# A change to a kernel

A Trainium2 kernel in Tile for eight cores. Each change is traced through the code before it is run; then its result is given, and at the end why.

## The inputs

From the reference program:

~~~python
kernel_name = 'mk_adj_resnorm_d2_adj_r2_97401a'
~~~

The reference program's inputs, by name, type and shape, before any split over the cores:

~~~text
x: bfloat16 [8, 1024, 384]
adj: bfloat16 [8, 1024, 1024]
L0_gnn_Wq: bfloat16 [384, 384]
L0_gnn_Wk: bfloat16 [384, 384]
L0_gnn_Wv: bfloat16 [384, 384]
L0_gnn_bv: bfloat16 [384]
L0_gnn_Wo: bfloat16 [384, 384]
L0_gnn_bo: bfloat16 [384]
L1_gnn_Wq: bfloat16 [384, 384]
L1_gnn_Wk: bfloat16 [384, 384]
L1_gnn_Wv: bfloat16 [384, 384]
L1_gnn_bv: bfloat16 [384]
L1_gnn_Wo: bfloat16 [384, 384]
L1_gnn_bo: bfloat16 [384]
~~~

## The kernel

This version passes the check below.

~~~python
import concourse.bass as bass
from concourse import mybir
from concourse.masks import make_identity
AF = mybir.ActivationFunctionType
OP = mybir.AluOpType
BF = mybir.dt.bfloat16
F32 = mybir.dt.float32
NTOK, D, H = 1024, 384, 12
SCALE = D ** -0.5
EPS = 1e-5
POOL_MUL = (4,)
NP = 16
RANKS = ("core_a", "core_b", "hbm")
def input_shard_spec():
    return {"x": (RANKS, None, None), "adj": (RANKS, None, None)}
def kernel(tc, ins, outs):
    nc = tc.nc
    out = outs[0]
    from contextlib import ExitStack
    with ExitStack() as es:
        cp = es.enter_context(tc.tile_pool(name="const", bufs=1))
        pp = es.enter_context(tc.tile_pool(name="pring", bufs=NP))
        ep = es.enter_context(tc.tile_pool(name="every", bufs=1))
        wp = es.enter_context(tc.tile_pool(name="work", bufs=2))
        ps_s = es.enter_context(tc.tile_pool(name="ps_s", bufs=3, space=bass.MemoryType.PSUM))
        ps_m = es.enter_context(tc.tile_pool(name="ps_m", bufs=1, space=bass.MemoryType.PSUM))
        ps_o = es.enter_context(tc.tile_pool(name="ps_o", bufs=1, space=bass.MemoryType.PSUM))
        xT0 = cp.tile([128, 3, NTOK], BF, name="xT0")
        xT1 = xT0
        xn0 = cp.tile([128, 8, D], BF, name="xn0")
        xn1 = cp.tile([128, 8, D], BF, name="xn1")
        adjT = cp.tile([128, 8, NTOK], BF, name="adjT")
        W = {}
        x = ins["x"]
        adj = ins["adj"]
        for l in range(2):
            for n in ("Wq", "Wk", "Wv", "Wo"):
                W[n, l] = cp.tile([128, 3, D], BF, name=f"{n}{l}")
        def loadw(n, l, lo=0, hi=D):
            nc.sync.dma_start_transpose(out=W[n, l][:, :, lo:hi], in_=ins[f"L{l}_gnn_{n}"][lo:hi, :])
        def loadx(c):
            nc.sync.dma_start_transpose(out=xT0[:, :, c * 512:(c + 1) * 512], in_=x[0, c * 512:(c + 1) * 512, :])
        def loada(c, k0, k1):
            nc.sync.dma_start_transpose(out=adjT[:, k0:k1, c * 512:(c + 1) * 512],
                                        in_=adj[0, c * 512:(c + 1) * 512, k0 * 128:k1 * 128])
        loadw("Wq", 0, 0, 128)
        loadw("Wk", 0, 0, 128)
        loadx(0)
        loada(0, 0, 4)
        loadw("Wv", 0)
        loadx(1)
        loada(0, 4, 8)
        loadw("Wq", 0, 128, 384)
        loadw("Wk", 0, 128, 384)
        loada(1, 0, 8)
        loadw("Wo", 0)
        for n in ("Wq", "Wk", "Wv", "Wo"):
            loadw(n, 1)
        nc.sync.dma_start(out=xn0[:], in_=x[0].rearrange("(a p) d -> p a d", p=128))
        bvt, cpad = {}, {}
        for l in range(2):
            bvt[l] = cp.tile([128, 3], BF, name=f"bv{l}")
            nc.scalar.dma_start(out=bvt[l][:], in_=ins[f"L{l}_gnn_bv"].rearrange("(a p) -> p a", p=128))
        bo = cp.tile([1, 2, D], BF, name="bo")
        for l in range(2):
            nc.scalar.dma_start(out=bo[:, l, :], in_=ins[f"L{l}_gnn_bo"].rearrange("(a p) -> a p", a=1))
        ident = cp.tile([128, 128], BF, name="ident")
        ident2 = cp.tile([128, 128], BF, name="ident2")
        make_identity(nc, ident[:])
        nc.gpsimd.tensor_scalar(ident2[:], ident[:], 2.0, 0.0, OP.mult, OP.add)
        idb = [ident2, ident]
        ones = cp.tile([128, 128], BF, name="ones")
        nc.gpsimd.memset(ones[:], 1.0)
        sel = cp.tile([128, 128], BF, name="sel")
        nc.gpsimd.memset(sel[:], 0.0)
        nc.gpsimd.memset(sel[0:1, :], 1.0)
        half = cp.tile([128, 4], F32, name="half")
        nc.gpsimd.memset(half[:], -0.5)
        for l in range(2):
            cpad[l] = cp.tile([128, D], BF, name=f"cpad{l}")
            nc.gpsimd.memset(cpad[l][:], 0.0)
        qT = cp.tile([128, 3, NTOK], BF, name="qT")
        kT = cp.tile([128, 2, 3, NTOK], BF, name="kT")
        V = cp.tile([128, 2, 8, D], BF, name="V")
        OT = cp.tile([128, 3, NTOK], BF, name="OT")
        E1 = cp.tile([128, 8, NTOK], BF, name="E1")
        E = [adjT, E1]
        mine = xn0
        def on_pe(l, c, g, kt):
            return kt == 0 or (l == 0 and c == 0 and g == 0 and kt < 4)
        def mtile():
            return ps_m.tile([128, 512], F32, name="misc")
        def exp_bias(kt, c):
            cs = slice(c * 512, (c + 1) * 512)
            nc.scalar.activation(E[1][:, kt, cs], adjT[:, kt, cs], AF.Exp)
            nc.vector.tensor_tensor(E[0][:, kt, cs], E[1][:, kt, cs], E[1][:, kt, cs], OP.mult)
        def rowbias(l):
            p = mtile()
            for j in range(3):
                nc.tensor.matmul(p[0:1, 0:D], bvt[l][:, j:j + 1], W["Wo", l][:, j, :], start=(j == 0), stop=(j == 2))
            nc.vector.tensor_tensor(cpad[l][0:1, :], p[0:1, 0:D], bo[0:1, l, :], OP.add)
        def proj(l, xT, wn, g, c, p, act=False):
            for j in range(3):
                nc.tensor.matmul(p, W[wn, l][:, j, g * 128:(g + 1) * 128], xT[:, j, c * 512:(c + 1) * 512],
                                 start=(j == 0), stop=(j == 2))
            if wn == "Wq":
                nc.vector.tensor_scalar_mul(qT[:, g, c * 512:(c + 1) * 512], p, SCALE)
            elif act:
                nc.scalar.copy(kT[:, l, g, c * 512:(c + 1) * 512], p)
            else:
                nc.vector.tensor_copy(kT[:, l, g, c * 512:(c + 1) * 512], p)
        def q_proj(l, xT, g, c):
            provided.add(("q", l, g, c))
            proj(l, xT, "Wq", g, c, mtile()[:])
        def k_proj(l, xT, g, c):
            provided.add(("k", l, g, c))
            proj(l, xT, "Wk", g, c, mtile()[:])
        def v_proj(l, xT, t):
            provided.add(("v", l, t))
            p = mtile()
            for j in range(3):
                nc.tensor.matmul(p[:, 0:D], xT[:, j, t * 128:(t + 1) * 128], W["Wv", l][:, j, :],
                                 start=(j == 0), stop=(j == 2))
            nc.vector.tensor_copy(V[:, l, t, :], p[:, 0:D])
        def scores(l, c, g, kt):
            need(("k", l, g, kt // 4), "scores")
            need(("q", l, g, c), "scores")
            P = pp.tile([128, 4, 512], BF, name="P")
            cs = slice(c * 512, (c + 1) * 512)
            pe = on_pe(l, c, g, kt)
            Ss = []
            for hp in range(2):
                S = ps_s.tile([128, 2, 512], F32, name="S")
                Ss.append(S)
                for i in range(2):
                    r = 32 * (2 * hp + i)
                    nc.tensor.matmul(S[:, i, :], kT[r:r + 32, l, g, kt * 128:(kt + 1) * 128],
                                     qT[r:r + 32, g, cs], start=True, stop=not pe)
            for hp in range(2):
                S = Ss[hp]
                if pe:
                    for i in range(2):
                        nc.tensor.matmul(S[:, i, :], idb[l][:], adjT0[:, cs] if kt == 0 else adjT[:, kt, cs],
                                         start=False, stop=True)
                Ph = P[:, 2 * hp:2 * hp + 2, :]
                nc.scalar.activation(Ph, S[:], AF.Exp)
                if not pe:
                    eng = nc.gpsimd if kt in POOL_MUL and not (c == 1 and g == 2) else nc.vector
                    eng.tensor_tensor(Ph, Ph, E[l][:, kt, cs].unsqueeze(1).broadcast_to([128, 2, 512]), OP.mult)
            return P
        def av(l, g, kt, P, OZ, half, first, last):
            qs = slice(half * 256, (half + 1) * 256)
            for h in range(4):
                hh = 4 * g + h
                nc.tensor.matmul(OZ[32 * h:32 * h + 32, 0:256], V[:, l, kt, hh * 32:hh * 32 + 32], P[:, h, qs],
                                 start=first, stop=False, skip_group_check=True)
            for h in range(4):
                nc.tensor.matmul(OZ[32 * h:32 * h + 32, 256:512], ones[:, 0:32], P[:, h, qs],
                                 start=False, stop=last, skip_group_check=True)
        def normalize(c, g, half, OZ):
            T1 = wp.tile([128, 256], F32, name="T1")
            R = wp.tile([128, 8], F32, name="R")
            T2 = wp.tile([128, 256], F32, name="T2")
            Os = wp.tile([128, 256], F32, name="Os")
            nc.vector.transpose(T1[:], OZ[:, 256:512])
            nc.vector.tensor_copy(Os[:], OZ[:, 0:256])
            nc.vector.reciprocal(R[:], T1[:].rearrange("p (b k) -> p b k", k=32)[:, :, 0])
            nc.vector.transpose(T2[:], R[:].unsqueeze(2).broadcast_to([128, 8, 32]))
            q0 = c * 512 + half * 256
            nc.vector.tensor_tensor(OT[:, g, q0:q0 + 256], Os[:], T2[:], OP.mult)
        KT_AV = [kt for kt in range(8) if kt not in POOL_MUL] + list(POOL_MUL)
        done = {}
        avq = []
        open_ = {}
        closed = {}
        bgq = []
        state = dict(step=0)
        held = {}
        def add_av(l, c, stream):
            for g in range(3):
                if g in stream:
                    avq.extend((l, c, g, kt, (0, 1)) for kt in KT_AV)
                else:
                    avq.extend((l, c, g, kt, (h,)) for h in range(2) for kt in KT_AV)
        def emit_av(cap, lag):
            n = 0
            while avq and n < cap:
                l, c, g, kt, halves = avq[0]
                if lag and state["step"] < state.get("hold", 0):
                    break
                if (l, c, g, kt) not in done or state["step"] - done[l, c, g, kt][1] < (min(lag, 2) if len(halves) == 2 else lag):
                    break
                first, last = kt == KT_AV[0], kt == KT_AV[-1]
                if first and n and len(halves) == 1:
                    break
                if ("v", l, kt) not in provided:
                    if lag:
                        break
                    need(("v", l, kt), "av")
                avq.pop(0)
                P = done[l, c, g, kt][0]
                for h in halves:
                    if first:
                        open_[l, c, g, h] = (ps_m if len(halves) == 2 and h == 1 else ps_o).tile(
                            [128, 512], F32, name="misc" if len(halves) == 2 and h == 1 else "OZ")
                    if len(halves) == 2:
                        held[l, c, g] = not last
                    av(l, g, kt, P, open_[l, c, g, h], h, first, last)
                    n += 1
                    if last:
                        normalize(c, g, h, open_.pop((l, c, g, h)))
                        closed[l, c, g, h] = state["step"]
                if last and len(halves) == 1:
                    state["hold"] = state["step"] + 1
                    break
        provided = set()
        def need(key, why):
            while key not in provided:
                if any(held.values()) or not bgq[0][0](force=True):
                    emit_av(1, 0)
                else:
                    print("forced", key, why, state["step"], bgq[0][2] if len(bgq[0]) > 2 else "")
                    bgq.pop(0)[1]()
        def emit_bg(k):
            while bgq and k > 0 and bgq[0][0]() and not any(held.values()):
                bgq.pop(0)[1]()
                k -= 1
        def steps(l, c, order, cap=3, lag=3, bg=1):
            for n, (g, kt) in enumerate(order):
                done[l, c, g, kt] = (scores(l, c, g, kt), state["step"])
                state["step"] += 1
                emit_av(cap, lag)
                emit_bg(bg(n) if callable(bg) else bg)
        def chunk_done(l, c):
            return lambda force=False: all(closed.get((l, c, g, h), 1 << 30) + (0 if force else 1 if (l, c) == (0, 1) else 2) <= state["step"] for g in range(3) for h in range(2))
        ysb = {}
        def finish_mm(l, tt):
            p = mtile()
            y = p[:, 0:D]
            ts_ = slice(tt * 128, (tt + 1) * 128)
            for g in range(3):
                nc.tensor.matmul(y, OT[:, g, ts_], W["Wo", l][:, g, :], start=(g == 0), stop=False)
            nc.tensor.matmul(y, sel[:], cpad[l][:], start=False, stop=True)
            ys = wp.tile([128, D], F32, name="ys")
            nc.vector.tensor_tensor(ys[:], y, (xn0 if l == 0 else xn1)[:, tt, :], OP.add)
            return ys
        def finish(l, tt, dst):
            ys = finish_mm(l, tt)
            st = wp.tile([128, 6], F32, name="st")
            mv = wp.tile([128, 2], F32, name="mv")
            rs = wp.tile([128, 1], F32, name="rs")
            ve = wp.tile([128, 1], F32, name="ve")
            nc.vector.bn_stats(st[:], ys[:])
            nc.vector.bn_aggr(mv[:], st[:])
            nc.vector.tensor_scalar_add(ve[:], mv[:, 1:2], EPS)
            nc.gpsimd.tensor_tensor(rs[:], ve[:], half[:, 0:1], OP.pow)
            nc.vector.tensor_scalar(dst[:, tt, :], ys[:], mv[:, 0:1], rs[:], OP.subtract, OP.mult)
        def to_xT(tt):
            pb = mtile()[:].bitcast(BF)
            for i in range(2):
                for j in range(3):
                    nc.tensor.transpose(pb[:, (2 * j + i) * 128:(2 * j + i + 1) * 128],
                                        xn1[:, tt + i, j * 128:(j + 1) * 128], ident[:])
            nc.vector.tensor_copy(xT1[:, :, tt * 128:(tt + 2) * 128],
                                  pb[:, 0:2 * D].rearrange("p (j k) -> p j k", j=3))
        def close0(c):
            cond = chunk_done(0, c)
            fs = [lambda t=t: finish(0, 4 * c + t, xn1) for t in range(3)]
            fs.append(lambda: to_xT(4 * c))
            fs.append(lambda: finish(0, 4 * c + 3, xn1))
            fs.append(lambda: None)
            fs.append(lambda: to_xT(4 * c + 2))
            fs += [lambda g=g: k_proj(1, xT1, g, c) for g in range(2)]
            fs += [lambda t=t: v_proj(1, xT1, 4 * c + t) for t in range(4)]
            fs += [lambda: k_proj(1, xT1, 2, c)]
            fs += [lambda g=g: q_proj(1, xT1, g, c) for g in range(3)]
            bgq.extend((cond, f) for f in fs)
        coll = {}
        def send(i):
            ev = ep.tile([128, 8, 2 * D], BF, name="every")
            stk = ExitStack()
            cc = stk.enter_context(tc.collective(replica_groups=[list(range(8))], shared_outs=[ev[:]], sems=1))
            (recv,) = cc.sems
            cc.remote_dma_broadcast_einops(ev[:], mine[:, 2 * i:2 * i + 2, :].rearrange("p t d -> p (t d)"),
                                           remote_sem=recv, repeat="R p f -> S p R f")
            coll[i] = (ev, stk, cc, recv)
        def store(i):
            ev, stk, cc, recv = coll.pop(i)
            cc.wait_inc(recv, 16, acquire=[ev[:]])
            stk.close()
            for r in range(8):
                eng = nc.sync if (r % 2 == 0 or i < 2) else nc.scalar
                eng.dma_start(out=out[r, i * 256:(i + 1) * 256, :].rearrange("(t p) d -> p t d", p=128),
                              in_=ev[:, r, :].rearrange("p (t d) -> p t d", t=2))
        ORD0 = [(g, kt) for g in range(3) for kt in range(8)]
        ORD1 = ([(0, kt) for kt in range(4)] + [(1, kt) for kt in range(4)] + [(0, kt) for kt in range(4, 8)]
                + [(1, kt) for kt in range(4, 8)] + [(2, kt) for kt in range(8)])
        always = lambda force=False: True
        adjT0 = adjT[:, 0, :]
        for l in range(2):
            for c in range(2):
                add_av(l, c, () if (l, c) == (1, 0) else (2,))
        with tc.manual_schedule(engines={mybir.EngineType.PE}):
            provided.update([("q", 0, 0, 0), ("k", 0, 0, 0)])
            p0 = ps_s.tile([128, 2, 512], F32, name="S")
            proj(0, xT0, "Wq", 0, 0, p0[:, 0, :])
            proj(0, xT0, "Wk", 0, 0, p0[:, 1, :], act=True)
            for kt in range(4, 8):
                exp_bias(kt, 0)
            bgq.extend((always, f) for f in
                       [lambda: k_proj(0, xT0, 0, 1)] + [lambda t=t: v_proj(0, xT0, t) for t in range(8)])
            for g in (1, 2):
                bgq.append((always, lambda g=g: k_proj(0, xT0, g, 0)))
                bgq.append((always, lambda g=g: q_proj(0, xT0, g, 0)))
                bgq.append((always, lambda g=g: k_proj(0, xT0, g, 1)))
                if g == 1:
                    bgq.extend((always, lambda kt=kt: exp_bias(kt, 0)) for kt in range(1, 4))
            bgq.extend((always, lambda g=g: q_proj(0, xT0, g, 1)) for g in range(3))
            bgq.extend((always, lambda l=l: rowbias(l)) for l in range(2))
            bgq.extend((always, lambda kt=kt: exp_bias(kt, 1)) for kt in range(1, 8))
            steps(0, 0, ORD0, bg=lambda n: 2)
            close0(0)
            steps(0, 1, ORD0, bg=lambda n: 1)
            assert not bgq
            close0(1)
            steps(1, 0, ORD1, bg=lambda n: 1)
            assert not bgq
            cond = chunk_done(1, 0)
            bgq.extend((cond, lambda t=t: finish(1, t, mine)) for t in range(4))
            bgq.append((cond, lambda: send(0)))
            bgq.extend([(cond, lambda: None)] * 5)
            bgq.append((cond, lambda: store(0)))
            bgq.append((cond, lambda: send(1)))
            steps(1, 1, ORD0)
            while avq:
                emit_av(99, 0)
            state["step"] += 2
            emit_bg(99)
            assert not avq and not bgq
            store(1)
            for i in (2, 3):
                finish(1, 2 * i, mine)
                finish(1, 2 * i + 1, mine)
                send(i)
                store(i)
~~~

## The check

Each version is built for the chip and then run in the instruction-level simulator with its race detector on. The run must end, and the outputs must be finite and agree with the reference within bounds. A version can fail by a data race, a semaphore race, a deadlock, NaN or inf, wrong values, a read of memory that it has not written, or a refusal by the build. The simulator fills memory that was never written with NaN and refuses most reads of bytes that still belong to an earlier tile. Tile gives a tile its slot at its first write; tiles of one tag take their slots in the order in which the code first writes them, while other ready work may be reordered; a deadlock over slots is found when the kernel is built.

## Change 1, to the kernel above

~~~diff
--- before.py
+++ after.py
@@ -1,4 +1,5 @@
 import concourse.bass as bass
+import numpy as np
 from concourse import mybir
 from concourse.masks import make_identity
 AF = mybir.ActivationFunctionType
@@ -8,6 +9,7 @@
 NTOK, D, H = 1024, 384, 12
 SCALE = D ** -0.5
 EPS = 1e-5
+R_LO, R_HI, E_LO, E_HI, F_TOL = 1e-30, 1e12, 2.1e-9, 4.8e8, 2.0
 POOL_MUL = (4,)
 NP = 16
 RANKS = ("core_a", "core_b", "hbm")
@@ -27,7 +29,8 @@
         ps_o = es.enter_context(tc.tile_pool(name="ps_o", bufs=1, space=bass.MemoryType.PSUM))
         xT0 = cp.tile([128, 3, NTOK], BF, name="xT0")
         xT1 = xT0
-        xn0 = cp.tile([128, 8, D], BF, name="xn0")
+        xn0f = cp.tile([128, 8 * D + 2], BF, name="xn0")
+        xn0 = xn0f[:, 0:8 * D].rearrange("p (a d) -> p a d", a=8)
         xn1 = cp.tile([128, 8, D], BF, name="xn1")
         adjT = cp.tile([128, 8, NTOK], BF, name="adjT")
         W = {}
@@ -56,7 +59,7 @@
         loadw("Wo", 0)
         for n in ("Wq", "Wk", "Wv", "Wo"):
             loadw(n, 1)
-        nc.sync.dma_start(out=xn0[:], in_=x[0].rearrange("(a p) d -> p a d", p=128))
+        nc.sync.dma_start(out=xn0, in_=x[0].rearrange("(a p) d -> p a d", p=128))
         bvt, cpad = {}, {}
         for l in range(2):
             bvt[l] = cp.tile([128, 3], BF, name=f"bv{l}")
@@ -74,6 +77,15 @@
         sel = cp.tile([128, 128], BF, name="sel")
         nc.gpsimd.memset(sel[:], 0.0)
         nc.gpsimd.memset(sel[0:1, :], 1.0)
+        par = np.zeros((128, 32), np.float32)
+        par[:, 0] = 1.0
+        for j in range(1, 16):
+            par[:, j] = [1.0 - 2.0 * (bin(p & j).count("1") % 2) for p in range(128)]
+        zw = cp.tile([128, 32], BF, name="zw")
+        nc.gpsimd.dma_start(out=zw[:], in_=nc.inline_tensor(par, name="parities")[:])
+        R_all = cp.tile([128, 24, 8], F32, name="R_all")
+        F_all = cp.tile([128, 24, 8], F32, name="F_all")
+        E_ext = cp.tile([128, 2, 512], BF, name="E_ext")
         half = cp.tile([128, 4], F32, name="half")
         nc.gpsimd.memset(half[:], -0.5)
         for l in range(2):
@@ -155,19 +167,41 @@
                 nc.tensor.matmul(OZ[32 * h:32 * h + 32, 0:256], V[:, l, kt, hh * 32:hh * 32 + 32], P[:, h, qs],
                                  start=first, stop=False, skip_group_check=True)
             for h in range(4):
-                nc.tensor.matmul(OZ[32 * h:32 * h + 32, 256:512], ones[:, 0:32], P[:, h, qs],
+                nc.tensor.matmul(OZ[32 * h:32 * h + 32, 256:512], zw[:], P[:, h, qs],
                                  start=False, stop=last, skip_group_check=True)
-        def normalize(c, g, half, OZ):
+        def normalize(l, c, g, half, OZ):
+            n = ((l * 2 + c) * 3 + g) * 2 + half
+            R = R_all[:, n, :]
             T1 = wp.tile([128, 256], F32, name="T1")
-            R = wp.tile([128, 8], F32, name="R")
             T2 = wp.tile([128, 256], F32, name="T2")
             Os = wp.tile([128, 256], F32, name="Os")
             nc.vector.transpose(T1[:], OZ[:, 256:512])
             nc.vector.tensor_copy(Os[:], OZ[:, 0:256])
-            nc.vector.reciprocal(R[:], T1[:].rearrange("p (b k) -> p b k", k=32)[:, :, 0])
-            nc.vector.transpose(T2[:], R[:].unsqueeze(2).broadcast_to([128, 8, 32]))
+            T1v = T1[:].rearrange("p (b k) -> p b k", k=32)
+            nc.vector.reciprocal(R, T1v[:, :, 0])
+            nc.vector.transpose(T2[:], R.unsqueeze(2).broadcast_to([128, 8, 32]))
             q0 = c * 512 + half * 256
             nc.vector.tensor_tensor(OT[:, g, q0:q0 + 256], Os[:], T2[:], OP.mult)
+            nc.vector.tensor_reduce(F_all[:, n, :], T1v[:, :, 1:16], mybir.AxisListType.X, OP.max,
+                                    apply_absolute_value=True)
+        def extremes(kt, c, i):
+            ev_, op = E1[:, kt, c * 512:(c + 1) * 512], (OP.min, OP.max)[i]
+            nc.gpsimd.tensor_tensor(E_ext[:, i, :], E1[:, 1, 0:512] if (kt, c) == (1, 1) else E_ext[:, i, :], ev_, op)
+        def verdict():
+            ok = wp.tile([128, 24, 8], F32, name="ok")
+            ok2 = wp.tile([128, 2], F32, name="ok2")
+            m = wp.tile([128, 2], F32, name="okm")
+            V_ = nc.vector
+            V_.tensor_reduce(ok2[:, 0:1], E_ext[:, 0, :], mybir.AxisListType.X, OP.min)
+            V_.tensor_reduce(ok2[:, 1:2], E_ext[:, 1, :], mybir.AxisListType.X, OP.max)
+            V_.tensor_scalar(m[:, 0:1], ok2[:, 0:1], E_LO, None, OP.is_gt)
+            V_.scalar_tensor_tensor(m[:, 0:1], ok2[:, 1:2], E_HI, m[:, 0:1], OP.is_lt, OP.mult)
+            V_.tensor_scalar(ok[:], R_all[:], R_LO, None, OP.is_gt)
+            V_.scalar_tensor_tensor(ok[:], R_all[:], R_HI, ok[:], OP.is_lt, OP.mult)
+            V_.scalar_tensor_tensor(ok[:], F_all[:], F_TOL, ok[:], OP.is_gt, OP.mult)
+            V_.tensor_reduce(m[:, 1:2], ok[:].rearrange("p a b -> p (a b)"), mybir.AxisListType.X, OP.min)
+            V_.tensor_tensor(xn0f[:, 8 * D:8 * D + 1], m[:, 0:1], m[:, 1:2], OP.mult)
+            V_.tensor_copy(xn0f[:, 8 * D + 1:8 * D + 2], m[:, 1:2])
         KT_AV = [kt for kt in range(8) if kt not in POOL_MUL] + list(POOL_MUL)
         done = {}
         avq = []
@@ -208,12 +242,14 @@
                     av(l, g, kt, P, open_[l, c, g, h], h, first, last)
                     n += 1
                     if last:
-                        normalize(c, g, h, open_.pop((l, c, g, h)))
+                        normalize(l, c, g, h, open_.pop((l, c, g, h)))
                         closed[l, c, g, h] = state["step"]
                 if last and len(halves) == 1:
                     state["hold"] = state["step"] + 1
                     break
         provided = set()
+        poolq = [lambda a=(kt, c, i): extremes(*a) for kt in range(1, 8) for c in range(2) for i in range(2)
+                 if (kt, c) != (1, 0)]
         def need(key, why):
             while key not in provided:
                 if any(held.values()) or not bgq[0][0](force=True):
@@ -231,21 +267,26 @@
                 state["step"] += 1
                 emit_av(cap, lag)
                 emit_bg(bg(n) if callable(bg) else bg)
+                if (l, c) == (0, 1) and poolq:
+                    poolq.pop(0)()
         def chunk_done(l, c):
             return lambda force=False: all(closed.get((l, c, g, h), 1 << 30) + (0 if force else 1 if (l, c) == (0, 1) else 2) <= state["step"] for g in range(3) for h in range(2))
         ysb = {}
-        def finish_mm(l, tt):
+        def finish_mm(l, tt, careful=False):
             p = mtile()
             y = p[:, 0:D]
             ts_ = slice(tt * 128, (tt + 1) * 128)
             for g in range(3):
                 nc.tensor.matmul(y, OT[:, g, ts_], W["Wo", l][:, g, :], start=(g == 0), stop=False)
-            nc.tensor.matmul(y, sel[:], cpad[l][:], start=False, stop=True)
+            if careful:
+                nc.tensor.matmul(y, ones[0:1, :], bo[0:1, l, :], start=False, stop=True)
+            else:
+                nc.tensor.matmul(y, sel[:], cpad[l][:], start=False, stop=True)
             ys = wp.tile([128, D], F32, name="ys")
             nc.vector.tensor_tensor(ys[:], y, (xn0 if l == 0 else xn1)[:, tt, :], OP.add)
             return ys
-        def finish(l, tt, dst):
-            ys = finish_mm(l, tt)
+        def finish(l, tt, dst, careful=False):
+            ys = finish_mm(l, tt, careful)
             st = wp.tile([128, 6], F32, name="st")
             mv = wp.tile([128, 2], F32, name="mv")
             rs = wp.tile([128, 1], F32, name="rs")
@@ -277,11 +318,12 @@
             bgq.extend((cond, f) for f in fs)
         coll = {}
         def send(i):
-            ev = ep.tile([128, 8, 2 * D], BF, name="every")
+            ev = ep.tile([128, 8, 2 * D + 2], BF, name="every")
+            w = 2 * D + (2 if i == 3 else 0)
             stk = ExitStack()
             cc = stk.enter_context(tc.collective(replica_groups=[list(range(8))], shared_outs=[ev[:]], sems=1))
             (recv,) = cc.sems
-            cc.remote_dma_broadcast_einops(ev[:], mine[:, 2 * i:2 * i + 2, :].rearrange("p t d -> p (t d)"),
+            cc.remote_dma_broadcast_einops(ev[:, :, 0:w], xn0f[:, 2 * i * D:2 * i * D + w],
                                            remote_sem=recv, repeat="R p f -> S p R f")
             coll[i] = (ev, stk, cc, recv)
         def store(i):
@@ -291,7 +333,73 @@
             for r in range(8):
                 eng = nc.sync if (r % 2 == 0 or i < 2) else nc.scalar
                 eng.dma_start(out=out[r, i * 256:(i + 1) * 256, :].rearrange("(t p) d -> p t d", p=128),
-                              in_=ev[:, r, :].rearrange("p (t d) -> p t d", t=2))
+                              in_=ev[:, r, 0:2 * D].rearrange("p (t d) -> p t d", t=2))
+            return ev
+        def careful():
+            bvr = wp.tile([1, 2, D], BF, name="bvr")
+            for l in range(2):
+                nc.sync.dma_start(out=bvr[:, l, :], in_=ins[f"L{l}_gnn_bv"].rearrange("(a p) -> a p", a=1))
+            nc.sync.dma_start(out=xn0, in_=x[0].rearrange("(a p) d -> p a d", p=128))
+            AX = mybir.AxisListType.X
+            for l in range(2):
+                src, dst = (xn0, xn1) if l == 0 else (xn1, xn0)
+                for t in range(8):
+                    pb = mtile()[:].bitcast(BF)
+                    for j in range(3):
+                        nc.tensor.transpose(pb[:, j * 128:(j + 1) * 128], src[:, t, j * 128:(j + 1) * 128], ident[:])
+                    nc.vector.tensor_copy(xT0[:, :, t * 128:(t + 1) * 128],
+                                          pb[:, 0:D].rearrange("p (j k) -> p j k", j=3))
+                for g in range(3):
+                    for c in range(2):
+                        k_proj(l, xT0, g, c)
+                        q_proj(l, xT0, g, c)
+                for t in range(8):
+                    p = mtile()
+                    for j in range(3):
+                        nc.tensor.matmul(p[:, 0:D], xT0[:, j, t * 128:(t + 1) * 128], W["Wv", l][:, j, :],
+                                         start=(j == 0), stop=False)
+                    nc.tensor.matmul(p[:, 0:D], ones[0:1, :], bvr[0:1, l, :], start=False, stop=True)
+                    nc.vector.tensor_copy(V[:, l, t, :], p[:, 0:D])
+                for t in range(8):
+                    ts_ = slice(t * 128, (t + 1) * 128)
+                    ab = pp.tile([128, 4, 512], BF, name="P")[:].rearrange("p a b -> p (a b)")[:, 0:NTOK]
+                    nc.sync.dma_start(out=ab, in_=adj[0, ts_, :])
+                    On = wp.tile([128, D], BF, name="On")
+                    for h in range(H):
+                        g, r = h // 4, 32 * (h % 4)
+                        S = ps_s.tile([128, 2, 512], F32, name="S")
+                        for c in range(2):
+                            cs = slice(c * 512, (c + 1) * 512)
+                            nc.tensor.matmul(S[:, c, :], qT[r:r + 32, g, ts_], kT[r:r + 32, l, g, cs],
+                                             start=True, stop=False)
+                            nc.tensor.matmul(S[:, c, :], idb[l][:], ab[:, cs], start=False, stop=True)
+                        Sf = S[:].rearrange("p a b -> p (a b)")
+                        st4 = wp.tile([128, 4], F32, name="st4")
+                        nc.vector.tensor_reduce(st4[:, 0:1], Sf, AX, OP.max, negate=True)
+                        nc.vector.tensor_reduce(st4[:, 1:2], Sf, AX, OP.max, apply_absolute_value=True)
+                        Pt = pp.tile([128, 4, 512], BF, name="P")[:].rearrange("p a b -> p (a b)")
+                        nc.scalar.activation(Pt[:, 0:NTOK], Sf, AF.Exp, bias=st4[:, 0:1], accum_out=st4[:, 2:3])
+                        nc.vector.reciprocal(st4[:, 2:3], st4[:, 2:3])
+                        nc.vector.tensor_scalar(st4[:, 1:2], st4[:, 1:2], 0.0, None, OP.not_equal)
+                        nc.vector.tensor_tensor(st4[:, 3:4], st4[:, 1:2], st4[:, 2:3], OP.mult)
+                        pb = mtile()[:].bitcast(BF)
+                        for kt in range(8):
+                            nc.tensor.transpose(pb[:, kt * 128:(kt + 1) * 128], Pt[:, kt * 128:(kt + 1) * 128], ident[:])
+                        PT = Pt[:, NTOK:2 * NTOK]
+                        nc.vector.tensor_copy(PT, pb[:, 0:NTOK])
+                        O = ps_o.tile([128, 512], F32, name="OZ")
+                        for kt in range(8):
+                            nc.tensor.matmul(O[:, 0:32], PT[:, kt * 128:(kt + 1) * 128], V[:, l, kt, h * 32:h * 32 + 32],
+                                             start=(kt == 0), stop=(kt == 7))
+                        nc.vector.tensor_scalar(On[:, h * 32:h * 32 + 32], O[:, 0:32], st4[:, 3:4], None, OP.mult)
+                    pb = mtile()[:].bitcast(BF)
+                    for j in range(3):
+                        nc.tensor.transpose(pb[:, j * 128:(j + 1) * 128], On[:, j * 128:(j + 1) * 128], ident[:])
+                    nc.vector.tensor_copy(OT[:, :, ts_], pb[:, 0:D].rearrange("p (j k) -> p j k", j=3))
+                    finish(l, t, dst, careful=True)
+            for i in range(4):
+                send(i)
+                store(i)
         ORD0 = [(g, kt) for g in range(3) for kt in range(8)]
         ORD1 = ([(0, kt) for kt in range(4)] + [(1, kt) for kt in range(4)] + [(0, kt) for kt in range(4, 8)]
                 + [(1, kt) for kt in range(4, 8)] + [(2, kt) for kt in range(8)])
@@ -322,6 +430,8 @@
             close0(0)
             steps(0, 1, ORD0, bg=lambda n: 1)
             assert not bgq
+            for f in poolq:
+                f()
             close0(1)
             steps(1, 0, ORD1, bg=lambda n: 1)
             assert not bgq
@@ -341,5 +451,16 @@
             for i in (2, 3):
                 finish(1, 2 * i, mine)
                 finish(1, 2 * i + 1, mine)
+                if i == 3:
+                    verdict()
                 send(i)
-                store(i)
+                ev = store(i)
+        okr = wp.tile([128, 1], BF, name="okr")
+        nc.vector.tensor_reduce(okr[:], ev[:, :, 2 * D], mybir.AxisListType.X, OP.min)
+        p = ps_m.tile([128, 512], F32, name="misc")
+        nc.tensor.matmul(p[0:1, 0:1], okr[:], ones[:, 0:1], start=True, stop=True)
+        bad = wp.tile([1, 1], mybir.dt.int32, name="bad")
+        nc.vector.tensor_scalar(bad[:], p[0:1, 0:1], 127.5, None, OP.is_lt)
+        badr = nc.values_load(bad[0:1, 0:1], min_val=0, max_val=1)
+        with tc.If(badr > 0):
+            careful()
~~~

### Trace

1. Diff, in order.
   - Constants and numpy.
   - `xn0f` [128, 3074] bf16, with `xn0` a view of columns 0..3071.
   - `zw`, a [128,32] parity table cast in by a gpsimd DMA.
   - `R_all`, `F_all` [128,24,8] and `E_ext` [128,2,512].
   - `av` uses `zw` in place of `ones`; `normalize` takes `l` and stores R and F.
   - `extremes` on gpsimd through `poolq`; `verdict` on vector.
   - `finish` gains a `careful` variant.
   - `ev` becomes [128,8,770], sent from `xn0f` with width `w`; `store` reads columns 0..767 and returns `ev`.
   - A final flag reduction, a one-column matmul, a register load, and `careful()` under `tc.If`.

2. Does the view break users of `xn0`? Its uses are `out=xn0`, `mine = xn0`, `dst[:, tt, :]`, `(xn0 if l == 0 else xn1)[:, tt, :]` and, in `careful`, `src[:, t, j * 128:(j + 1) * 128]`, all legal on a three-dimensional view. No `xn0[:]` on a tile remains necessary. Partitions still come from dim 0.

3. Does `zw` keep the denominator? Column 0 is 1.0 everywhere, columns 1..15 are ±1, and 16..31 are zero from `np.zeros`. OZ row 32h+m, columns 256..511, now holds the column-m sum. After the 32x32 block transpose, `T1v[:, :, 0]` holds the m=0 sum, as the old code also read. T2 broadcasts R over 32 and transposes back, so every output row of a head gets the same 1/sum. All 32 rows of each head are written, because `zw` has 32 columns. The accumulation start is unchanged: the V matmul with `start=first` clears the quadrant's bits, and the first `zw` write at columns 256..511 overwrites. The Trainium skill's PSUM page states exactly that for clear bits.

4. `zw` load: float32 in DRAM to bf16 in SBUF. Casting requires the software path, and the line issues it from `nc.gpsimd`, which the Trainium skill's DMA page names as the engine for a cast.

5. `normalize` indices: n = ((l*2+c)*3+g)*2+half. First is (0,0,0,0) → 0, a middle one (1,0,0,0) → 12, last (1,1,2,1) → 23. The 24 rows are each written once. The added F reduction reads T1 after the OT multiply; T1 has two slots and its release simply follows that read, so no cycle appears. Vector reads SBUF there, free axis only.

6. Does `extremes` read unwritten bytes? The list runs kt 1..7, c 0..1, i 0..1 without (1,0): 26 entries. The first two are (1,1,0) and (1,1,1); the line picks `E1[:, 1, 0:512] if (kt, c) == (1, 1)`, so `E_ext` is not read before its first write in either half. Later entries combine with it.

7. Are E1's chunks all written before those reads? The initial `bgq` has 1+8+9+3 (the extra exp_bias trips)+2+7 entries, and the nine comes from g=1,2 with three projections each plus three layer-0 q projections. `steps(0, 0)` allows two per step, so 30 entries empty by step 14. Could `held` stall them? Within `steps(0, 0)`, `held` is set only for g=2 of (0,0), whose scores start at step 16. So every `exp_bias` is emitted before `steps(0, 1)` begins. 24 steps there pop 24 entries, and `for f in poolq` runs the last two. E1 has no later writer. The gpsimd operands are SBUF, and each output lane stays in its own partition, so no cross-core hazard exists among the Q7 cores.

8. Verdict: `ok2` columns 0 and 1, and `m` columns 0 and 1, are all written before they are read. R_all and F_all are complete because avq is drained before `store(1)`. The products land in xn0f columns 3072 and 3073, which the x load and `finish` never touch, so they cannot be lost. Both columns exist before `send(3)`.

9. Send widths: i=0 sends columns 0..767; i=2 sends 1536..2303; i=3 sends 2304..3073, width 770, the end of xn0f exactly. For i<3 columns 768..769 of `ev` stay unwritten. Are they read? `store` takes `0:2 * D` only. The flag read `ev[:, :, 2 * D]` uses the `ev` of i=3, where column 768 was sent by every rank and acquired by `cc.wait_inc(recv, 16, acquire=[ev[:]])`. The partial-width destination is a strided view; its internals are not printed.

10. Space, in bytes per partition, 32-byte padding.
    - Constants: xT0 6144, xn0f 6176, xn1 6144, adjT 16384, weights 18432, bv 64, bo 1536, four squares 1024, zw 64, R_all and F_all 1536, E_ext 2048, half 32, cpad 1536, qT 6144, kT 12288, V 12288, OT 6144, E1 16384 = 114368.
    - Ring 16×4096 = 65536; `every` 12320.
    - Work per buffer: T1, T2, Os 3072; ys 1536; four small 128; ok 768; ok2, okm 64; bvr 1536; On 768; st4, okr, bad 96 = 7968; two buffers 15936.
    - Sum 208160 against about 212,800, so about 4,600 remain. That fits, unless hidden allocations exceed the remainder.

11. PSUM: 3×2+1+1 = 8 banks already, and new code reuses the tags `S`, `misc` and `OZ`. The eight bf16 transposes of `careful` take 1024×2 = 2048 bytes, one bank.

12. Flag: okr is 1 per partition when all ranks agree; the sum over 128 partitions is 128, and `is_lt` 127.5 gives 0. Could bf16 blur it? 0, 1 and min are exact, and the sum is fp32. Every rank holds the same flags, so all take the same branch and no peer waits alone in the collective.

13. Might the tests fire on ordinary inputs? R_LO and R_HI are wide. F must exceed 2: with 1024 terms of spread s, the signed sum has size about 32s, and all 15 would need to fall under 2. For uniform-like weights that could happen, and then `careful` runs. In it, scores use reloaded adj (adjT having been squared over), a row max is subtracted, biases enter through K=1 matmuls, and `x` is reloaded. st4 columns are each written before they are read: 0 and 1 by reductions, 2 by the accumulator, 3 by the product. The ring holds `ab` plus one `Pt` per head in 16 slots, so slots do not deadlock.

14. `careful` contains no DMA transposes, so its sends do not meet crossbar traffic of its own. A collective inside `tc.If` and `nc.values_load` depend on builder lines that are not printed; nothing printed shows a refusal.

15. Weighing: no fault was established. The riskiest new access is `ev[:, :, 2 * D]` after the collective closed; width `w` = 770 at i=3 and the acquiring wait close it. Remaining doubts are the margin of about 4,600 bytes and the conditional collective. The forecast is a pass.

Verdict before the run: it passes the check (chance of passing: 70 in 100).

### Result

The version was refused by the build.

~~~text
AssertionError: tensor_tensor on nc.gpsimd: min with in0 dt.bfloat16, in1 dt.bfloat16 and out dt.bfloat16 has no Pool-engine datapath: with a floating-point out the Pool engine runs only pow, or add, subtract and mult on floating-point inputs (neuron-cc: NCC_IBIR766 "the Pool engine only supports pow/add/subtract/mult for float TensorTensor", or NCC_IXCG966 / NCC_IXCG083 when in0 is a 32- or 64-bit integer); use nc.vector.tensor_tensor
~~~

## Trying a fix

The message refuses a `min` on `nc.gpsimd` with in0, in1 and out all bfloat16: for a floating-point out the Pool engine runs only pow, add, subtract and mult. The line is in `extremes`: `nc.gpsimd.tensor_tensor(E_ext[:, i, :], ...)`, whose `op` is `(OP.min, OP.max)[i]`. The first `poolq` entry, (1, 1, 0), takes OP.min, so the build stops there; i = 1 would meet the same rule with OP.max. A repair can put both operations on an engine that has them. `nc.vector` does, as the message says, and one word changes it for all 26 entries. The other gpsimd arithmetic printed is mult, add and pow, so no further place has the slip; the reductions and comparisons in `verdict` are already on vector.

~~~diff
--- before.py
+++ after.py
@@ -187,5 +187,5 @@
         def extremes(kt, c, i):
             ev_, op = E1[:, kt, c * 512:(c + 1) * 512], (OP.min, OP.max)[i]
-            nc.gpsimd.tensor_tensor(E_ext[:, i, :], E1[:, 1, 0:512] if (kt, c) == (1, 1) else E_ext[:, i, :], ev_, op)
+            nc.vector.tensor_tensor(E_ext[:, i, :], E1[:, 1, 0:512] if (kt, c) == (1, 1) else E_ext[:, i, :], ev_, op)
         def verdict():
             ok = wp.tile([128, 24, 8], F32, name="ok")
~~~

Vector takes elementwise min and max on bfloat16 in SBUF, and both inputs start at partition 0, so the refusal goes. The 26 operations keep their order and dependencies, and no space is added. What remains is what the early stop hid: the 770-column send, the register load, the collective inside `tc.If` and the margin of about 4,600 bytes. None shows a fault in the printed lines, so a pass is somewhat more likely than not. Chance of passing: 66 in 100.

The patched version passed the check.

The run confirms that the refusal is gone and that no second fault shows in the check. The patched version was not run on a chip. The patch cures the fault for the check: all 26 updates of `E_ext` keep their operands and operations, and only the engine changes. It gives up running them on Pool beside vector work. Nothing printed needs the same mend.

## Why change 1 failed

The rule that decides the case comes from the message: a `tensor_tensor` operation on Pool is legal only together with its dtypes, and a floating-point output leaves it four operations, three of which need floating-point inputs. The Trainium skill's GPSIMD page already sends elementwise max to VectorE, on speed grounds. Before the change the kernel's `tensor_tensor` calls that could go to gpsimd used only `OP.mult` and `OP.pow`, which are among the four.

On a chip. The build refuses this version, so no program exists and nothing reaches a chip.

The trace in hindsight. Step 7 stopped short: "The gpsimd operands are SBUF, and each output lane stays in its own partition". That is true, but it tested only memory and partitions and took the operation for legal. It never set `OP.min` and `OP.max` beside the `BF` of `E_ext` and `E1`. Step 6 walked the same call for unwritten bytes only. Apart from the cause, step 8's "The products land in xn0f columns 3072 and 3073" is wrong for the second column: column 3072 takes the product, and column 3073 takes a copy of `m[:, 1:2]`.

The printed lines gave a cue: min and max were new to that engine. Without the message's rule the cue raises a question only.

The forecast in step 15 falls with this omission. Step 14's "nothing printed shows a refusal" speaks of the conditional collective and the register load, which the patched version keeps and the build accepts, so it stands. The counts hold on recounting: 26 entries in `poolq`, 30 in `bgq`, and 208160 bytes with about 4,600 left.

To carry over. When a change adds a `tensor_tensor` on `nc.gpsimd`, check the operation together with the input and output dtypes, as well as the memory: a float output there allows only `pow`, or `add`, `subtract` and `mult` on float inputs.
